# A change to a kernel

A Trainium2 kernel in raw Bass. Each change is traced through the code before it is run; then its result is given, and at the end why.

## The inputs

From the reference program:

~~~python
kernel_name = 'mk_adj_ffn_d2_adj_r2_697c00'
~~~

The reference program's inputs, by name, type and shape:

~~~text
x: float32 [2048, 256]
adj: float32 [2048, 2048]
L0_ffn_gate_w: float32 [64, 256]
L0_ffn_w1: float32 [64, 256, 128]
L0_ffn_w3: float32 [64, 256, 128]
L0_ffn_w2: float32 [64, 128, 256]
L0_ffn_sw1: float32 [256, 256]
L0_ffn_sw3: float32 [256, 256]
L0_ffn_sw2: float32 [256, 256]
L1_gnn_W_sa: float32 [256, 256]
L1_gnn_a_sa: float32 [1, 512]
L1_gnn_W_gcnb: float32 [256, 256]
L1_gnn_b_gcnb: float32 [256]
L1_gnn_Wa: float32 [1, 512]
L1_gnn_ba: float32 [1]
L1_gnn_Wb: float32 [1, 512]
L1_gnn_bb: float32 [1]
L1_ffn_Wg: float32 [256, 8]
L1_ffn_W1: float32 [8, 256, 256]
L1_ffn_b1: float32 [8, 256]
L1_ffn_W2: float32 [8, 256, 256]
L1_ffn_b2: float32 [8, 256]
L1_ffn_gamma: float32 [8, 256]
L1_ffn_beta: float32 [8, 256]
~~~

## The kernel

This version passes the check below. Parts that the changes do not touch are left out, as marked.

~~~python
from contextlib import ExitStack
import concourse.bass as bass
from concourse import mybir
P = 128
N = 2048
D = 256
NT = N // P
DC = D // P
E0, H0, CAP = 64, 128, 512
E1, H1 = 8, 256
TOPK = 2
ROUTE_SCALE = 2.5
EPS = 1e-5
PAIRS = N * TOPK
U = 4
V = 8
T0 = -(-(PAIRS // P + E0 - 1) // U) * U
T1 = PAIRS // P + E1 - 1
# ... lines 19 to 46 left out
def sweep(eng, step, first, lo, hi, last, per, chain=None, links=0):
    for t in range(first, lo):
        step(t, t, 0)
    turns = (hi - lo) // per
    with eng.Fori(0, turns) as i:
        if chain:
            chain.enter(i + 1, links)
        for c in range(lo, lo + per):
            step(per * i + c, c, i)
        if chain:
            chain.leave(turns + 1)
    for t in range(hi, last):
        step(t, t, 0)
def within(t, n):
    return not isinstance(t, int) or 0 <= t < n
def wait(eng, sem, value):
    if not isinstance(value, int) or value > 0:
        eng.wait_ge(sem, value)
def if_more(eng, tiles, rest, sems):
# ... lines 66 to 68 left out
    with eng.Else():
        for signal, value in sems:
            eng.sem_inc(signal, value)
def build(nc, x, adjb, gate, sw13, sw2, moe0, wgnn, wsaT, acol, wab, bab, bgcn, wg1, w1, w2, b1, b2, gamma, beta, out):
    ctx = ExitStack()
    with ctx:
# ... lines 75 to 80 left out
        xn_dram = [dram("xn0_dram", (N, D)), dram("xn1_dram", (N, D))]
        TT = [T0, T1]
# ... lines 83 to 95 left out
        xg = sb("xg", [P, U, D])
# ... lines 97 to 144 left out
        nrm = sb("nrm", [P, 2, P])
        rden = sb("rden", [P, 2])
        srn = sb("srn", [P, NT])
        vab = sb("vab", [P, NT, 2])
        att = sb("att", [P, U, 4])
        spare = rowsQ[:, :, :].rearrange("p t d -> p (t d)")
        lg, sel, rt1 = (spare[:, k * NT * E0:(k + 1) * NT * E0].rearrange("p (t e) -> p t e", e=E0) for k in range(3))
        mx8 = sb("mx8", [P, NT, 8])
        ix8 = sb("ix8", [P, NT, 8], U32)
        ixf = sb("ixf", [P, NT, TOPK])
        onehot = slbc[:, :].rearrange("p (k t e) -> p k t e", k=TOPK, e=E0)
        spare_b = spare[:, 3 * NT * E0:NT * DA].bitcast(BF16)
        cnt = spare_b[:, 0:NT * E0].rearrange("p (t e) -> p t e", e=E0)
        pre = spare_b[:, NT * E0:(2 * NT + 1) * E0].rearrange("p (t e) -> p t e", e=E0)
        tot = sb("tot", [P, 4, E0])
        tot_n = sb("tot_n", [P, E0])
        toti = sb("toti", [P, E0], I32)
        slot = sb("slot", [P, TOPK, NT])
        slot_i = sb("slot_i", [P, TOPK, NT], I32)
        sp_i = sb("sp_i", [P, TOPK, NT], I32)
        sp_f = sb("sp_f", [P, TOPK, NT])
        sq_f = sb("sq_f", [P, TOPK, NT])
        back = sb("back", [P, TOPK, NT], I32)
        wts = sb("wts", [P, TOPK, NT])
        ws = sb("ws", [P, 4, NT])
        et_f = sb("et_f", [P, 1])
        et_i = sb("et_i", [P, 1], I32)
        et_junk = sb("et_junk", [P, E0])
        et_row = [sb("et_row0", [1, T0], I32), sb("et_row1", [1, T1], I32)]
        tiles_i = sb("tiles_i", [1, 1], I32)
        tab = [sb("tab0", [P, T0], I32), sb("tab1", [P, T1], I32)]
        idx_t = sb("idx_t", [P, V, 1], I32)
        tab_f = sb("tab_f", [P, T0])
        tab_n = sb("tab_n", [P, T1])
        pair_tab = sb("pair_tab", [P, T1], I32)
        pair_t = sb("pair_t", [P, V, 1], I32)
        onehot_p = [b[:, :, :].rearrange("p a n -> p (a n)").bitcast(F16)[:, 0:TOPK * N].rearrange("p (k t q) -> p k t q", k=TOPK, q=P)
                    for b in (inc_buf, adj_buf)]
        rows_flat = rowsP[:, :, :].rearrange("p t d -> p (t d)")
        onehot_q = [rows_flat.bitcast(F16)[:, 0:TOPK * NT * T].rearrange("p (k t q) -> p k t q", k=TOPK, q=T) for T in TT]
        backs = [b[:, u, :] for b in (xg, y_sb) for u in range(U)]
        xg1, y1_sb = (adj_buf[:, h, :].rearrange("p (v d) -> p v d", v=V) for h in range(2))
        back4 = [adj_buf[:, 0, :], adj_buf[:, 1, :], w1_rows[:, 0:N], w1_rows[:, N:2 * N]]
        bank = [ctx.enter_context(nc.psum_tensor(f"bank{i}", [P, 512], F32)) for i in range(6)]
        banks67 = ctx.enter_context(nc.psum_tensor("banks67", [P, 1024], F32))
        bank += [banks67[:, 0:512], banks67[:, 512:1024]]
        names = """totals_read halves ln0_done scaled st_y fill_ready filled const_in consts mask_ready count_done nrm_ready head_ready inc_ready adj_free prod_done x1_done
            dve pool_ch stats_ready rstd_ready ln_ready tr_done xts_ready xT_ready proj_done gnn_in
            lg_ready cnt_ready pos_done rt_ready  oh_ready table_done tab_ready et_in sh_h sh_t sh_g sh_y sh_x
            w0_ready slw_ready slbc_done slbc_ready e_neg e_exp e_ready pa_done pe_done at_z at_t o_ready o_t x3_done
            out_done gb_in w12_in pool_passed waits_passed wcol_ready sc_ready proj_used""".split()
        s = {n: sem(n) for n in names}
        x_in = [sem(f"x_in{i}") for i in range(4)]
        adj4_in = [sem(f"adj4_in{i}") for i in range(4)]
        adj_in = [sem(f"adj_in{i}") for i in range(2)]
        xn_out = [sem(f"xn_out{i}") for i in range(2)]
        m = [{n: sem(f"{n}_{l}") for n in "idx_ready tr_done x_ready h_done th_ready g_ready y_done y_ready wt_ready var_ready sd_ready pair_ready".split()}
             for l in range(2)]
        xg_in = [sem(f"xg_in{i}") for i in range(U)]
        xg_more = [sem(f"xg_more{i}") for i in range(U)]
        wm_in = [sem(f"wm_in{i}") for i in range(U)]
        wm_more = [sem(f"wm_more{i}") for i in range(U)]
        y_more = [sem(f"y_more{i}") for i in range(U)]
        y_out = [sem(f"y_out{i}") for i in range(U)]
        back_in = [sem(f"back_in{i}") for i in range(2 * U)]
        back_used = sem("back_used")
        y1_out = [sem(f"y1_out{i}") for i in range(V)]
        xg1_in = [sem(f"xg1_in{i}") for i in range(V)]
        back4_in = [sem(f"back4_in{i}") for i in range(4)]
        block = ctx.enter_context(nc.Block())
        tiled = [a.rearrange("(t p) d -> t p d", p=P) for a in xn_dram]
        y_tiled = [a.rearrange("(t p) d -> t p d", p=P) for a in y_dram]
        CONSTS = 12
        @block.sync
        def _(sp):
            def load_adj(t, dst, signal):
                sp.dma_start(dst, adjb[bass.ds(t, 1), :, :].rearrange("a p n -> (a p) n")).then_inc(signal, 16)
            load_adj(0, adj4[0], adj4_in[0])
            for q in range(4):
                sp.dma_start(xs[:, 4 * q:4 * q + 4, :], x[4 * q * P:(4 * q + 4) * P, :].rearrange("(t p) d -> p t d", p=P)).then_inc(x_in[q], 16)
            for u in range(1, 4):
                load_adj(u, adj4[u], adj4_in[u])
            for dst, src in ((gate_sb[:, :, :], gate), (sw13_sb[:, :, :], sw13), (sw2_sb[:, :, :], sw2),
                             (wc_sb[:, :, 0:D], wgnn[:, :, 0:D]), (wc_sb[:, :, DA:DA + D], wgnn[:, :, D:2 * D]),
                             (wsaT_sb[:, :, :], wsaT), (acol_sb[:, :, :], acol), (wab_sb[:, :, :], wab),
                             (bab_sb[:, :], bab.partition_broadcast(P)), (bgcn_sb[:, :], bgcn.partition_broadcast(P)),
                             (wg1_sb[:, :, :], wg1), (b1_sb[:, :, :], b1),):
                sp.dma_start(dst, src).then_inc(s["const_in"], 16)
            sp.wait_ge(s["fill_ready"], 1)
            with sp.Fori(MAIN // U, T0 // U) as i:
                sp.dma_start(y_dram[0].rearrange("(i u p) d -> i p u d", u=U, p=P)[bass.ds(i, 1), :, :, :].rearrange("a p u d -> (a p) u d"),
                             xg[:, :, :]).then_inc(s["filled"], 16)
            def store_row(layer, t, c):
                half = c % 2
                sp.wait_ge(s["ln_ready"], 2 * NT * layer + t + 1)
                sp.dma_start(tiled[layer][bass.ds(t, 1), :, :].rearrange("a p n -> (a p) n"), xn_t[:, half, :]).then_inc(xn_out[half], 16)
            def loads_and_rows(t, c, i):
                if within(t + 4, NT):
                    sp.wait_ge(s["inc_ready"], t + 1)
                    load_adj(t + 4, adj4[c % 4], adj4_in[c % 4])
                if within(t - 3, NT):
                    store_row(0, t - 3, c - 3)
            sweep(sp, loads_and_rows, 0, 4, NT - 4, NT + 3, 4)
# ... lines 248 to 252 left out
            def load_w(t, u, loads):
                e = sp.value_load(et_row[0][0:1, bass.ds(t, 1)], min_val=0, max_val=E0 - 1)
                sp.dma_start(wm[:, u, :], moe0[bass.ds(e, 1), :, :].rearrange("a p n -> (a p) n")).then_inc(loads[u], 16)
            def store_y(layer, t, u, stores):
                sp.wait_ge(m[layer]["y_ready"], t + 1)
                sp.dma_start(y_tiled[layer][bass.ds(t, 1), :, :].rearrange("a p n -> (a p) n"), y_sb[:, u, :]).then_inc(stores[u], 16)
# ... lines 259 to 274 left out
            sp.wait_ge(s["inc_ready"], NT)
            for half in range(2):
                load_adj(half, adj_buf[:, half, :], adj_in[half])
            def loads_and_rows1(t, c, i):
                if within(t + 2, NT):
# ... lines 280 to 282 left out
                if within(t - 2, NT):
                    store_row(1, t - 2, c - 2)
            sweep(sp, loads_and_rows1, 0, 2, NT - 2, NT, 2)
            sp.wait_ge(s["pe_done"], NT)
            sp.dma_start(gam_bc, gamma.rearrange("e d -> (e d)").partition_broadcast(P).rearrange("p (e d) -> p e d", e=E1)).then_inc(s["gb_in"], 16)
            sp.dma_start(bet_bc, beta.rearrange("e d -> (e d)").partition_broadcast(P).rearrange("p (e d) -> p e d", e=E1)).then_inc(s["gb_in"], 16)
            sp.dma_start(b2_sb, b2.rearrange("(a e) d -> a e d", a=1)).then_inc(s["gb_in"], 16)
            for t in range(NT - 2, NT):
                store_row(1, t, t)
            routed(1)
            for v in range(V):
                sp.wait_ge(y1_out[v], 16 * len(range(v, T1, V)))
            for q in range(4):
                for k in range(TOPK):
                    sp.dma_start(back4[q].rearrange("p (k t d) -> p k t d", k=TOPK, d=D)[:, k],
                                 y_dram[1].rearrange("(k q t p) d -> k q p t d", k=TOPK, q=4, p=P)[k, q]).then_inc(back4_in[q], 16)
            with sp.Fori(0, NT) as i:
                sp.wait_ge(s["x3_done"], NT + i + 1)
                sp.dma_start(out.rearrange("(t p) d -> t p d", p=P)[bass.ds(i, 1), :, :].rearrange("a p n -> (a p) n"),
                             xs[:, bass.ds(i, 1), :].rearrange("p a d -> p (a d)")).then_inc(s["out_done"], 16)
            sp.wait_ge(s["out_done"], 16 * NT)
        @block.gpsimd
        def _(pool):
            own = Chain(pool, s["pool_ch"])
            own.link(pool.memset(ident[:, :], 0.0))
            own.link(pool.memset(tri_b[:, :], 1.0))
            own.link(pool.affine_select(out=ident[:, :], in_=ident[:, :], compare_op=ALU.not_equal, fill=1.0, base=0,
                                        pattern=[[-1, P]], channel_multiplier=1))
            own.link(pool.affine_select(out=tri_b[:, :], in_=tri_b[:, :], compare_op=ALU.is_gt, fill=0.0, base=0,
                                        pattern=[[1, P]], channel_multiplier=-1))
            own.link(pool.memset(ones_b[:, :], 1.0))
            own.link(pool.memset(ones_e[:, :], 1.0))
            own.link(pool.memset(ones_f[:, :], 1.0))
            own.link(pool.iota(iota_e[:, :], pattern=[[1, P]], base=0, channel_multiplier=0, allow_small_or_imprecise_dtypes=True))
            own.link(pool.iota(tile_no[:, :], pattern=[[0, 1]], base=0, channel_multiplier=1, allow_small_or_imprecise_dtypes=True))
            own.link(pool.iota(token_no[:, :], pattern=[[P, NT]], base=1, channel_multiplier=1, allow_small_or_imprecise_dtypes=True))
            own.link(pool.memset(eps_sb[:, :], EPS))
            pool.sem_inc(s["consts"], 1)
            own.link(pool.tensor_copy(iota_h[:, :], iota_e[:, :]))
            pool.tensor_copy(token_h[:, :], token_no[:, :]).then_inc(s["halves"], 1)
            pool.memset(xg[:, :, :], 0.0).then_inc(s["fill_ready"], 1)
            def add_adj(t, u):
                half = u % 2
                pool.wait_ge(s["head_ready"], t + 1)
                pool.tensor_tensor(inc_buf[:, half, :], inc_buf[:, half, :], adj4[u], ALU.add).then_inc(s["inc_ready"], 1)
# ... lines 328 to 341 stand in the diff
                    pool.wait_ge(xn_out[half], 16 * (NT // 2) * (layer + 1))
                for u in range(V if layer else U):
                    gather_rows(layer, u, u, False, xg1_in if layer else xg_in)
                if layer == 0:
                    with pool.Fori(1, MAIN // U) as i:
                        for u in range(U):
# ... lines 348 to 354 stand in the diff
                                        in_=y1_sb[:, u, :], in_offset=None,
                                        bounds_check=PAIRS - 1, oob_is_err=False).then_inc(y1_out[u], 16)
            def gather_results():
                for u in range(U):
                    pool.wait_ge(y_out[u], 16 * (MAIN // U))
                n = 0
                for t in range(NT):
                    for k in range(TOPK):
                        if n >= 2 * U:
                            pool.wait_ge(back_used, n - 2 * U + 1)
                        pool.indirect_dma_start(out=backs[n % (2 * U)], out_offset=None, in_=y_dram[0],
                                                in_offset=bass.IndirectOffsetOnAxis(ap=back[:, k, t:t + 1], axis=0)).then_inc(back_in[n % (2 * U)], 16)
                        n += 1
            pool.wait_ge(s["filled"], 16 * (T0 - MAIN) // U)
            gather_tiles(0)
            def gather_more():
                with pool.Fori(MAIN // U, T0 // U) as i:
                    for u in range(U):
                        gather_rows(0, U * i + u, u, True, xg_more)
                for q in y_more:
                    pool.wait_ge(q, 16 * (T0 - MAIN) // U)
            pool.wait_ge(s["rt_ready"], 1)
            pool.wait_ge(m[0]["tr_done"], MAIN)
            if_more(pool, tiles_i[0:1, 0:1], gather_more, [(m[0]["idx_ready"], T0 - MAIN), (s["pool_passed"], T0 - MAIN)])
            gather_results()
            gather_tiles(1)
# ... lines 381 to 387 stand in the diff
        @block.scalar
        def _(act):
            act.wait_ge(s["consts"], 1)
            def sqrt_var(n):
                act.wait_ge(s["stats_ready"], n)
                act.activation(rstd[:, :], mv[:, :, 1], ACT.Sqrt, bias=eps_sb[:, 0:1]).then_inc(s["rstd_ready"], 1)
            def sqrt_count(t, half, reused):
                act.wait_ge(s["count_done"], t + 1)
                if reused:
                    wait(act, s["head_ready"], t - 1)
                act.activation(nrm[:, half, :], bank[half][:, 0:P], ACT.Sqrt).then_inc(s["nrm_ready"], 1)
            def sqrt_row(g, c):
                act.wait_ge(s["stats_ready"], g + 2)
                act.activation(rsl[:, c % 2:c % 2 + 1], mvl[:, c % 2, 1:2], ACT.Sqrt, bias=eps_sb[:, 0:1]).then_inc(s["rstd_ready"], 1)
            def copy_T(g, t, half, full):
                act.wait_ge(s["tr_done"], g + 2)
                wait(act, s["proj_done"], g)
                src = bank[4 + half][:, 0:D].rearrange("p (c n) -> p c n", c=DC)
                if full:
                    act.activation(xT[:, :, bass.ds(t * P, P)], src, ACT.Copy)
                act.activation(xT_t[:, half, :, :], src, ACT.Copy).then_inc(s["xts_ready"], 1)
            act.sem_inc(s["proj_done"], 1)
            def aggregation_step(t, c, i):
                if within(t + 1, NT):
                    sqrt_count(t + 1, (c + 1) % 2, c >= 1)
                if within(t - 2, NT):
                    sqrt_row(t - 2, c)
                if within(t - 4, NT):
                    copy_T(t - 4, t - 4, c % 2, True)
            sqrt_count(0, 0, False)
            sqrt_var(1)
            sweep(act, aggregation_step, 0, 6, NT - 2, NT + 4, 2)
            act.dma_start(w1_sb[:, :, :], w1.rearrange("e p n -> p e n")).then_inc(s["w12_in"], 16)
            act.dma_start(w2_sb[:, :, :], w2.rearrange("e p n -> p e n")).then_inc(s["w12_in"], 16)
            act.wait_ge(s["proj_done"], NT + 1)
            act.activation(lg[:, 0:NT // 2, :], bank[6][:, :].rearrange("p (t e) -> p t e", e=E0), ACT.Copy).then_inc(s["lg_ready"], 1)
            act.activation(lg[:, NT // 2:NT, :], bank[7][:, :].rearrange("p (t e) -> p t e", e=E0), ACT.Copy).then_inc(s["lg_ready"], 1)
            act.wait_ge(s["sc_ready"], 1)
            act.activation(ws[:, 0:2, :], mx8[:, :, 0:TOPK].rearrange("p t k -> p k t"), ACT.Exp, scale=-1.0).then_inc(s["w0_ready"], 1)
            def shared_tanh(c):
                for h in range(2):
                    act.wait_ge(s["sh_h"], 2 * c + h + 1)
                    if c:
                        act.wait_ge(s["sh_g"], 2 * (c - 1) + h + 1)
# ... lines 432 to 434 left out
            def copy_x(layer, t, half, reused):
                act.wait_ge(m[layer]["tr_done"], t + 1)
                if reused:
                    act.wait_ge(m[layer]["h_done"], t - 1)
                act.activation(xT_t[:, half, :, :], bank[half][:, 0:D].rearrange("p (c n) -> p c n", c=DC), ACT.Copy).then_inc(m[layer]["x_ready"], 1)
            def tanh_z(t, half, reused):
                act.wait_ge(m[0]["h_done"], t + 1)
                if reused:
                    wait(act, m[0]["g_ready"], t - 1)
# ... lines 444 to 493 left out
            def gates(t, half):
                act.wait_ge(s["pa_done"], t + 1)
                wait(act, s["o_ready"], t)
                for k in range(2):
                    act.activation(att[:, half, k:k + 1], bank[2 + half][:, D + k:D + k + 1], ACT.Tanh, scale=0.5,
                                   bias=vab[:, bass.ds(t, 1), k]).then_inc(s["at_t"], 1)
            def tanh_o(t, half):
                act.wait_ge(s["o_ready"], t + 1)
                wait(act, s["x3_done"], t)
# ... lines 503 to 505 left out
            def attention_step(t, c, i):
                if within(t + 2, NT):
                    exp_e(t + 2)
                if within(t - 3, NT):
                    copy_T(2 * NT + t - 3, t - 3, (c + 1) % 2, False)
                if within(t, NT):
                    gates(t, c % 2)
                    tanh_o(t, c % 2)
                if within(t - 1, NT):
                    sqrt_row(2 * NT + t - 1, c - 1)
            sweep(act, attention_step, 0, 4, NT - 2, NT + 3, 2)
# ... lines 517 to 520 left out
            def copy_w1(t, half, reused):
                e = act.value_load(et_row[1][0:1, bass.ds(t, 1)], min_val=0, max_val=E1 - 1)
                if reused:
                    act.wait_ge(m[1]["h_done"], t - 1)
                act.activation(w1_t[:, half, :], w1_sb[:, bass.ds(e, 1), :].rearrange("p a n -> p (a n)"), ACT.Copy).then_inc(m[1]["wt_ready"], 1)
            def relu_h(t, half, reused):
                e = act.value_load(et_row[1][0:1, bass.ds(t, 1)], min_val=0, max_val=E1 - 1)
                act.wait_ge(m[1]["h_done"], t + 1)
                if reused:
                    wait(act, m[1]["y_done"], t - 1)
                for c in range(DC):
                    act.activation(g_t[:, half, c, :], bank[2 + half][:, c * P:(c + 1) * P], ACT.Relu,
                                   bias=b1_sb[:, bass.ds(e, 1), c]).then_inc(m[1]["g_ready"], 1)
# ... lines 534 to 537 left out
            act.wait_ge(s["const_in"], 16 * CONSTS)
# ... lines 539 to 541 left out
            def expert_step1(t, c, i):
                if within(t + 1, T1):
                    copy_w1(t + 1, (c + 1) % 2, c >= 1)
                    copy_x(1, t + 1, (c + 1) % 2, c >= 1)
                if within(t, T1):
                    relu_h(t, c % 2, True)
                if within(t - 3, T1):
                    sd_y(t - 3, (c - 3) % U)
            sweep(act, expert_step1, 0, 4, T1 // V * V - 4, T1 + 3, V)
        @block.vector
        def _(dve):
            own = Chain(dve, s["dve"])
            link = own.link
            dve.sem_inc(s["tr_done"], 1)
            dve.wait_ge(s["consts"], 1)
            def normalise(dst, t):
                return dve.tensor_scalar(dst, xs[:, t, :], mv[:, t, 0:1], rstd[:, t:t + 1], ALU.subtract, ALU.mult)
            def mask_adj(t, turn, u):
                dve.wait_ge(adj4_in[u], 16 * turn + 16)
                wait(dve, s["count_done"], t - 1)
                dve.tensor_scalar(mask[:, u % 2, :], adj4[u], 0.0, None, ALU.is_gt).then_inc(s["mask_ready"], 1)
# ... lines 563 to 572 left out
            def heads(t, u, reused):
                half = u % 2
                dve.wait_ge(s["nrm_ready"], t + 1)
                if reused:
                    wait(dve, s["prod_done"], t - 1)
                link(dve.tensor_scalar(nrm[:, half, :], nrm[:, half, :], 1e-12, None, ALU.max))
                link(dve.reciprocal(nrm[:, half, :], nrm[:, half, :]))
                dve.scalar_tensor_tensor(out=inc_buf[:, half, :].rearrange("p (t i) -> p t i", i=P),
                                         in0=adj4[u].rearrange("p (t i) -> p t i", i=P), scalar=0.0,
                                         in1=nrm[:, half, :].unsqueeze(1).to_broadcast([P, NT, P]),
                                         op0=ALU.is_gt, op1=ALU.mult).then_inc(s["head_ready"], 1)
            def passed():
                dve.sem_inc(s["waits_passed"], 1)
            def statistics(t, half):
                passed()
                link(dve.bn_stats(st6l[:, half, :], xs[:, bass.ds(t, 1), :].rearrange("p a d -> p (a d)")))
                passed()
                dve.bn_aggr(mvl[:, half, :], st6l[:, half, :]).then_inc(s["stats_ready"], 1)
            def normalise_row(g, layer, t, c):
# ... lines 592 to 594 left out
                wait(dve, s["tr_done"], g)
                wait(dve, xn_out[half], 16 * (NT // 2) * layer + 8 * (t - half))
                dve.tensor_scalar(xn_t[:, half, :], xs[:, bass.ds(t, 1), :].rearrange("p a d -> p (a d)"), mvl[:, half, 0:1], rsl[:, half:half + 1],
                                  ALU.subtract, ALU.mult).then_inc(s["ln_ready"], 1)
            def finish_rows(t, half):
                dve.wait_ge(s["prod_done"], t + 1)
                link(dve.reciprocal(rden[:, half:half + 1], bank[2 + half][:, D:D + 1]))
                row = xs[:, bass.ds(t, 1), :].rearrange("p a d -> p (a d)")
                dve.scalar_tensor_tensor(out=row, in0=bank[2 + half][:, 0:D], scalar=rden[:, half:half + 1], in1=row,
                                         op0=ALU.mult, op1=ALU.add).then_inc(s["x1_done"], 1)
                dve.wait_ge(s["x1_done"], t + 1)
# ... lines 606 to 612 left out
            last.then_inc(s["ln0_done"], 1)
            heads(1, 1, False)
            mask_adj(2, 0, 2)
            def aggregation_step(t, c, i):
                if within(t, NT):
                    heads(t, c % 4, True)
                if within(t + 1, NT):
                    mask_adj(t + 1, i + (c + 1) // 4, (c + 1) % 4)
                if within(t - 2, NT):
                    finish_rows(t - 2, c % 2)
                if within(t - 3, NT):
                    normalise_row(t - 3, 0, t - 3, c - 3)
            sweep(dve, aggregation_step, 2, 6, NT - 2, NT + 3, 4, own, 20)
            def choose(layer):
                E, T = (E0, T0) if layer == 0 else (E1, T1)
# ... lines 628 to 635 left out
                dve.sem_inc(s["sc_ready"], 1)
# ... lines 637 to 640 left out
                for k in range(TOPK):
                    last = dve.tensor_tensor(oh[:, k], iota_e[:, 0:E].unsqueeze(1).to_broadcast([P, NT, E]),
# ... lines 643 to 648 left out
                dve.sem_inc(s["cnt_ready"], 1)
            def weigh(layer):
                E = E1 if layer else E0
                dve.wait_ge(s["pos_done"], layer + 1)
                dve.tensor_copy(tot_n[:, 0:E], bank[5][:, 256:256 + E]).then_inc(s["totals_read"], 1)
                dve.wait_ge(s["w0_ready"], layer + 1)
                if layer == 0:
# ... lines 656 to 660 left out
                    for k in range(TOPK):
                        last = dve.scalar_tensor_tensor(out=wts[:, k, :], in0=ws[:, k, :], scalar=ROUTE_SCALE, in1=ws[:, 3, :], op0=ALU.mult, op1=ALU.mult)
# ... lines 663 to 667 left out
            def count_tiles(layer):
                E = E1 if layer else E0
                dve.wait_ge(s["totals_read"], layer + 1)
# ... lines 671 to 686 left out
            def place(layer):
                E = E1 if layer else E0
                oh = onehot[:, :, :, 0:E]
                if layer == 0:
# ... lines 691 to 695 left out
                    for b in range(2):
                        pos = bank[6 + b][:, :].rearrange("p (t e) -> p t e", e=E)
                        h = slice(b * NT // 2, (b + 1) * NT // 2)
                        last = dve.tensor_tensor(rt1[:, h, :], rt1[:, h, :], pos, ALU.add)
# ... lines 700 to 713 left out
            def onehots(layer):
                T = TT[layer]
                dve.wait_ge(s["halves"], 1)
                for k in range(TOPK):
                    last = dve.tensor_tensor(onehot_q[layer][:, k], iota_h[:, 0:T].unsqueeze(1).to_broadcast([P, NT, T]),
# ... lines 719 to 722 left out
                    dve.tensor_tensor(onehot_p[layer][:, k], iota_h[:, :].unsqueeze(1).to_broadcast([P, NT, P]),
                                      sp_h[:, k, :].unsqueeze(2).to_broadcast([P, NT, P]), ALU.is_equal).then_inc(s["oh_ready"], 1)
                if layer == 0:
                    link(dve.tensor_scalar(sq_f[:, :, :], slot[:, :, :], DROPPED, None, ALU.is_lt))
                    link(dve.tensor_tensor(slot[:, :, :], slot[:, :, :], sq_f[:, :, :], ALU.mult))
                    link(dve.tensor_tensor(wts[:, :, :], wts[:, :, :], sq_f[:, :, :], ALU.mult))
                    link(dve.tensor_copy(back[:, :, :], slot[:, :, :]))
            def keep_table(layer):
                dve.wait_ge(s["table_done"], layer + 1)
                T = TT[layer]
                link(dve.tensor_copy(tab_f[:, 0:T], bank[6][:, 0:T]))
                link(dve.scalar_tensor_tensor(out=tab_f[:, 0:T], in0=tab_f[:, 0:T], scalar=-1.0, in1=bank[6][:, T0:T0 + T], op0=ALU.add, op1=ALU.add))
                link(dve.tensor_copy(tab[layer][:, :], tab_f[:, 0:T]))
                link(dve.tensor_scalar(tab[layer][:, :], tab[layer][:, :], N - 1, None, ALU.bitwise_and))
                if layer:
                    link(dve.tensor_scalar(tab_n[:, :], tab_f[:, 0:T], 0.0, NOWHERE, ALU.is_lt, ALU.mult))
                    link(dve.tensor_tensor(tab_n[:, :], tab_n[:, :], tab_f[:, 0:T], ALU.add))
                    link(dve.tensor_scalar(tab_f[:, 0:T], bank[6][:, T0:T0 + T], 0.0, float(N), ALU.is_gt, ALU.mult))
                    link(dve.tensor_tensor(tab_n[:, :], tab_n[:, :], tab_f[:, 0:T], ALU.add))
                    link(dve.tensor_copy(pair_tab[:, :], tab_n[:, :]))
                else:
                    link(dve.memset(rowsP[:, :, D:DA], 1.0))
                dve.sem_inc(s["tab_ready"], 1)
            choose(0)
            def shared_gates(c):
                for h in range(2):
                    dve.wait_ge(s["sh_t"], 2 * c + h + 1)
                    link(dve.scalar_tensor_tensor(out=sav[:, h, :], in0=sth[:, h, :], scalar=1.0, in1=bank[2 * h][:, :], op0=ALU.add, op1=ALU.mult))
                    if c:
                        dve.wait_ge(s["sh_y"], 4 * c)
                    dve.scalar_tensor_tensor(out=sg[:, h, :], in0=bank[2 * h + 1][:, :], scalar=0.5, in1=sav[:, h, :],
                                             op0=ALU.mult, op1=ALU.mult).then_inc(s["sh_g"], 1)
            def shared_add(t):
                dve.wait_ge(s["sh_y"], t + 1)
                dve.tensor_tensor(xs[:, t, :], bank[4 + t % 2][:, 0:D], xs[:, t, :], ALU.add).then_inc(s["sh_x"], 1)
            shared_gates(0)
            weigh(0)
            shared_add(0)
            shared_add(1)
            count_tiles(0)
            shared_add(2)
            shared_add(3)
            place(0)
            shared_gates(1)
# ... lines 767 to 776 stand in the diff
                if reused:
                    wait(dve, m[0]["y_done"], t - 1)
                dve.scalar_tensor_tensor(out=g_t[:, half, 0, :], in0=bank[2 + half][:, P:2 * P], scalar=0.5, in1=av[:, half, 0:P],
                                         op0=ALU.mult, op1=ALU.mult).then_inc(m[0]["g_ready"], 1)
            def copy_y(stores, t, u, turn):
                dve.wait_ge(m[0]["y_done"], t + 1)
                wait(dve, stores[u], 16 * turn)
                dve.tensor_copy(y_sb[:, u, :], bank[4 + u % 2][:, 0:D]).then_inc(m[0]["y_ready"], 1)
            def gated(first, n):
                stores = y_more if first else y_out
                gate_h(first, 0, first > 0)
                gate_h(first + 1, 1, first > 0)
                copy_y(stores, first, 0, 0)
                gate_h(first + 2, 0, True)
                copy_y(stores, first + 1, 1, 0)
                turns = (n - 4) // U
                def step(t, u, turn):
                    gate_h(t, u % 2, True)
                    copy_y(stores, t - 1, (u - 1) % U, turn)
                def some(i):
                    for j in range(U):
                        step(first + U * i + 3 + j, (3 + j) % U, i + (j >= 2))
                rolled(dve, turns, some, own, U)
                for t in range(first + U * turns + 3, first + n):
                    gate_h(t, t % 2, True)
                    copy_y(stores, t - 1, (t - 1) % U, (t - 1 - first) // U)
                copy_y(stores, first + n - 1, (n - 1) % U, (n - 1) // U)
            gated(0, MAIN)
            dve.wait_ge(s["rt_ready"], 1)
            for q in y_out:
                dve.wait_ge(q, 16 * MAIN // U)
            if_more(dve, tiles_i[0:1, 0:1], lambda: gated(MAIN, T0 - MAIN),
                    [(m[0]["g_ready"], T0 - MAIN), (m[0]["y_ready"], T0 - MAIN), (s["dve"], T0 - MAIN)])
            shared_gates(3)
            dve.wait_ge(s["const_in"], 16 * CONSTS)
            dve.wait_ge(s["wcol_ready"], DC)
            link(dve.tensor_copy(slw[:, :, :], wc_sb[:, :, D:D + 1].to_broadcast([P, DC, P])))
            link(dve.tensor_copy(wc_sb[:, :, DA + D:2 * DA], wab_sb[:, :, 0:2]))
            link(dve.tensor_copy(wv_sb[:, :, :], wab_sb[:, :, 2:4]))
            link(dve.tensor_scalar(half_bab[:, :], bab_sb[:, :], 0.5, None, ALU.mult))
            dve.sem_inc(s["gnn_in"], 1)
            def combine(t):
                for k in range(TOPK):
                    n = TOPK * t + k
# ... lines 821 to 824 left out
            def norm_t(t):
                dve.wait_ge(s["rstd_ready"], 1 + NT + t + 1)
                link(dve.reciprocal(rstd[:, t:t + 1], rstd[:, t:t + 1]))
                dve.wait_ge(s["tr_done"], NT + t)
# ... lines 829 to 844 left out
            def exponents(t):
                v = lambda a: a.rearrange("p (t i) -> p t i", i=P)
                link(dve.tensor_tensor(v(negs[:, :]), slbc[:, bass.ds(t * P, P)].unsqueeze(1).to_broadcast([P, NT, P]),
                                       srn[:, :].unsqueeze(2).to_broadcast([P, NT, P]), ALU.add))
                dve.scalar_tensor_tensor(out=negs[:, :], in0=negs[:, :], scalar=0.01, in1=negs[:, :], op0=ALU.mult, op1=ALU.min).then_inc(s["e_neg"], 1)
            def attention(t, turn, half, reused):
                dve.wait_ge(s["e_exp"], t + 1)
                dve.wait_ge(adj_in[half], 16 * turn + 16)
                if reused:
# ... lines 854 to 866 left out
                dve.scalar_tensor_tensor(out=av[:, half, :], in0=bank[half][:, 0:D], scalar=att[:, half, 2:3], in1=av[:, half, :],
                                         op0=ALU.mult, op1=ALU.add).then_inc(s["o_ready"], 1)
            def add_nodes(t, half):
                dve.wait_ge(s["o_t"], t + 1)
                row = xs[:, bass.ds(t, 1), :].rearrange("p a d -> p (a d)")
                link(dve.scalar_tensor_tensor(out=row, in0=th[:, half, :], scalar=0.5, in1=row, op0=ALU.mult, op1=ALU.add))
                dve.tensor_scalar(row, row, 0.5, None, ALU.add).then_inc(s["x3_done"], 1)
                dve.wait_ge(s["x3_done"], t + 1)
                statistics(t, half)
            dve.wait_ge(s["slbc_ready"], 4)
            exponents(0)
            attention(0, 0, 0, False)
            exponents(1)
            attention(1, 0, 1, False)
            exponents(2)
            finish_nodes(0, 0)
            def attention_step(t, c, i):
                if within(t + 1, NT):
                    attention(t + 1, i + (c + 1) // 2, (c + 1) % 2, True)
                if within(t + 2, NT):
                    exponents(t + 2)
                if within(t - 1, NT):
                    add_nodes(t - 1, (c - 1) % 2)
                if within(t - 2, NT):
                    normalise_row(2 * NT + t - 2, 1, t - 2, c)
                if within(t, NT):
                    finish_nodes(t, c % 2)
            sweep(dve, attention_step, 1, 3, NT - 3, NT + 2, 2, own, 20)
            choose(1)
            weigh(1)
            count_tiles(1)
            place(1)
            onehots(1)
            keep_table(1)
            dve.wait_ge(s["et_in"], 32)
            dve.wait_ge(s["gb_in"], 48)
            def expert_step1(t, c, i):
                u, w, v = c % U, (c - 2) % U, (c - 2) % V
                if within(t - 2, T1):
                    e = dve.value_load(et_row[1][0:1, bass.ds(t - 2, 1)], min_val=0, max_val=E1 - 1)
                    dve.wait_ge(m[1]["sd_ready"], t - 1)
                    link(dve.reciprocal(att[:, w, 1:2], att[:, w, 0:1]))
                    wait(dve, y1_out[v], 16 * (i + (c - 2) // V))
                    normed = dve.tensor_scalar(y1_sb[:, v, :], bank[4 + w][:, 0:D], mvl[:, w, 0:1], att[:, w, 1:2], ALU.subtract, ALU.mult)
# ... lines 911 to 916 stand in the diff
                    dve.bn_stats(st6l[:, c % 2, :], bank[4 + u][:, 0:D]).then_inc(s["st_y"], 1)
                if within(t - 2, T1):
                    dve.wait_ge(s["scaled"], t - 1)
                    dve.tensor_tensor(y1_sb[:, v, :], y1_sb[:, v, :], bet_bc[:, bass.ds(e, 1), :].rearrange("p a d -> p (a d)"), ALU.add).then_inc(m[1]["y_ready"], 1)
                if within(t, T1):
# ... lines 922 to 928 stand in the diff
                for k in range(TOPK):
                    for j in range(4):
                        t = 4 * q + j
                        last = dve.scalar_tensor_tensor(out=xs[:, t, :], in0=rows[:, k, j, :], scalar=wts[:, k, t:t + 1], in1=xs[:, t, :],
                                                        op0=ALU.mult, op1=ALU.add)
                        if k:
                            last.then_inc(s["x3_done"], 1)
                    if k == 0:
                        link(last)
        @block.tensor
        def _(pe):
            pe.wait_ge(s["consts"], 1)
            def count(t, half, reused):
                pe.wait_ge(s["mask_ready"], t + 1)
                if reused:
                    pe.wait_ge(s["nrm_ready"], t - 1)
                for j in range(NT):
                    last = pe.matmul(bank[half][:, 0:P], ones_b[:, :], mask[:, half, j * P:(j + 1) * P], start=(j == 0), stop=(j == NT - 1))
                last.then_inc(s["count_done"], 1)
            def product(ready, t, half, lhs, rhs, cols, dst, done):
                pe.wait_ge(ready, t + 1)
                for j in range(NT):
                    last = pe.matmul(dst[:, 0:cols], lhs[:, half, j * P:(j + 1) * P], rhs[:, j, 0:cols], start=(j == 0), stop=(j == NT - 1))
                last.then_inc(done, 1)
            def aggregate(t, half, reused):
                if reused:
                    wait(pe, s["x1_done"], t - 1)
                product(s["inc_ready"], t, half, inc_buf, rowsP, D + 1, bank[2 + half], s["prod_done"])
            count(0, 0, False)
            count(1, 1, False)
            pe.wait_ge(s["const_in"], 16 * CONSTS)
            pe.wait_ge(s["ln0_done"], 1)
            aggregate(0, 0, False)
            def transposes(g, half):
                pe.wait_ge(s["ln_ready"], g + 1)
                for c in range(DC):
                    last = pe.transpose(bank[4 + half][:, c * P:(c + 1) * P], xn_t[:, half, c * P:(c + 1) * P], ident[:, :])
                last.then_inc(s["tr_done"], 1)
            def logits(phase, t, half, w, dst):
                g = NT * phase + t
                pe.wait_ge(s["xts_ready"], g + 1)
                for c in range(DC):
                    last = pe.matmul(dst, xT_t[:, half, c, :], w[:, c, :], start=(c == 0), stop=(c == DC - 1))
                last.then_inc(s["proj_done"], 1)
            def aggregation_step(t, c, i):
                if within(t + 1, NT):
                    count(t + 1, (c + 1) % 2, c >= 1)
                if within(t, NT):
                    aggregate(t, c % 2, True)
                if within(t - 3, NT):
                    transposes(t - 3, (c - 3) % 2)
                if within(t - 4, NT):
                    logits(0, t - 4, c % 2, gate_sb, banks67[:, bass.ds((t - 4) * E0, E0)])
            sweep(pe, aggregation_step, 1, 5, NT - 1, NT + 4, 2)
# ... lines 983 to 1015 left out
            for c in range(3):
# ... lines 1017 to 1022 left out
                if c == 0:
                    pe.wait_ge(s["totals_read"], 1)
# ... lines 1025 to 1030 left out
            def tr_x(layer, loads, rows, t, half, turn, reused):
                pe.wait_ge(loads, 16 * turn + 16)
                if reused:
                    wait(pe, m[layer]["x_ready"], t - 1)
                for c in range(DC):
                    last = pe.transpose(bank[half][:, c * P:(c + 1) * P], rows[:, c * P:(c + 1) * P], ident[:, :])
                last.then_inc(m[layer]["tr_done"], 1)
            def hidden0(loads, t, u, turn, reused):
# ... lines 1039 to 1041 left out
                if reused:
                    wait(pe, m[0]["g_ready"], t - 1)
# ... lines 1044 to 1054 left out
            def tr_x0(loads, t, u, turn, reused):
                tr_x(0, loads[u], xg[:, u, :], t, u % 2, turn, reused)
            def experts0(first, n):
                later, b = first > 0, first // U
                loads, weights = (xg_more, wm_more) if later else (xg_in, wm_in)
# ... lines 1060 to 1082 left out
            if_more(pe, tiles_i[0:1, 0:1], lambda: experts0(MAIN, T0 - MAIN),
                    [(m[0][q], T0 - MAIN) for q in ("tr_done", "h_done", "y_done")])
# ... lines 1085 to 1122 left out
            def attend(t, turn, half, reused):
                if reused:
# ... lines 1125 to 1130 left out
            def attention_step(t, c, i):
                if within(t, NT):
                    attend(t, i + c // 2, c % 2, c >= 2)
                if within(t - 2, NT):
                    transposes(2 * NT + t - 2, c % 2)
                if within(t - 3, NT):
                    logits(2, t - 3, (c - 3) % 2, wg1_sb, bank[6][:, bass.ds((t - 3) * E1, E1)])
            sweep(pe, attention_step, 0, 4, NT, NT + 3, 2)
            positions(1, E1, [bank[7]], bank[5])
            fill_table(1)
            def hidden1(t, u, reused):
# ... lines 1142 to 1144 left out
                if reused:
                    wait(pe, m[1]["g_ready"], 2 * t - 2)
# ... lines 1147 to 1151 left out
            def down1(t, u):
                half = u % 2
                e = pe.value_load(et_row[1][0:1, bass.ds(t, 1)], min_val=0, max_val=E1 - 1)
                pe.wait_ge(m[1]["g_ready"], 2 * t + 2)
                if not isinstance(t, int) or t >= U:
                    wait(pe, m[1]["y_ready"], t - U + 1)
                for k in range(DC):
                    pe.matmul(bank[4 + u][:, 0:D], g_t[:, half, k, :], w2_sb[:, bass.ds(e, 1), k * D:(k + 1) * D].rearrange("p a d -> p (a d)"), start=(k == 0), stop=False)
                pe.matmul(bank[4 + u][:, 0:D], ones_f[0:1, :], b2_sb[0:1, bass.ds(e, 1), :].rearrange("p a d -> p (a d)"), start=False, stop=True).then_inc(m[1]["y_done"], 1)
# ... lines 1161 to 1163 left out
            def expert_step1(t, c, i):
                if within(t + 1, T1):
                    tr_x(1, xg1_in[(c + 1) % V], xg1[:, (c + 1) % V, :], t + 1, (c + 1) % 2, i + (c + 1) // V, c >= 1)
                if within(t, T1):
                    hidden1(t, c % U, c >= 2)
                if within(t - 1, T1):
                    down1(t - 1, (c - 1) % U)
            sweep(pe, expert_step1, -1, V - 1, T1 // V * V - 1, T1 + 1, V)
def kernel(x, adj, L0_ffn_gate_w, L0_ffn_w1, L0_ffn_w3, L0_ffn_w2, L0_ffn_sw1, L0_ffn_sw3, L0_ffn_sw2, L1_gnn_W_sa, L1_gnn_a_sa,
# ... lines 1173 to 1185 left out
    columns = np.concatenate([wa[:, :D], wb[:, :D], wa[:, D:], wb[:, D:]], axis=0).T
    arrays = {
# ... lines 1188 to 1190 left out
        "sw13": np.concatenate([chunked(L0_ffn_sw1), chunked(L0_ffn_sw3)], axis=2),
        "sw2": chunked(L0_ffn_sw2),
        "moe0": np.concatenate([per_expert(L0_ffn_w1), per_expert(L0_ffn_w3), per_expert(L0_ffn_w2)], axis=2),
        "wgnn": np.concatenate([chunked(L1_gnn_W_sa), chunked(L1_gnn_W_gcnb)], axis=2),
# ... lines 1195 to 1214 left out
~~~

## The check

Each version is built for the chip and then run in the instruction-level simulator with its race detector on. The run must end, and the outputs must be finite and agree with the reference within bounds. A version can fail by a data race, a semaphore race, a deadlock, NaN or inf, wrong values, a read of memory that it has not written, or a refusal by the build. The simulator fills memory that was never written with NaN and refuses most reads of bytes that still belong to an earlier tile.

## Change 1, to the kernel above

~~~diff
--- before.py
+++ after.py
@@ -328,14 +328,16 @@
             with pool.Fori(0, NT // 4) as i:
                 for u in range(4):
                     add_adj(4 * i + u, u)
-            def gather_rows(layer, t, u, wait, signals=xg_in):
-                if wait:
-                    pool.wait_ge(m[layer]["tr_done"], t - (V if layer else U) + 1)
+            def gather(layer, u, signals):
+                pool.indirect_dma_start(out=(xg1 if layer else xg)[:, u, :], out_offset=None, in_=xn_dram[layer],
+                                        in_offset=bass.IndirectOffsetOnAxis(ap=idx_t[:, u, 0:1], axis=0)).then_inc(signals[u], 16)
+            def gather_rows(layer, t, u, reused, signals=xg_in):
+                if reused:
+                    pool.wait_ge(m[layer]["tr_done"], t - U + 1)
                 pool.tensor_copy(idx_t[:, u, :], tab[layer][:, bass.ds(t, 1)]).then_inc(m[layer]["idx_ready"], 1)
                 pool.wait_ge(m[layer]["idx_ready"], t + 1)
                 pool.sem_inc(s["pool_passed"], 1)
-                pool.indirect_dma_start(out=(xg1 if layer else xg)[:, u, :], out_offset=None, in_=xn_dram[layer],
-                                        in_offset=bass.IndirectOffsetOnAxis(ap=idx_t[:, u, 0:1], axis=0)).then_inc(signals[u], 16)
+                gather(layer, u, signals)
             def gather_tiles(layer):
                 pool.wait_ge(s["tab_ready"], layer + 1)
                 for half in range(2):
@@ -348,7 +350,6 @@
                             gather_rows(layer, U * i + u, u, True)
             def scatter_results(t, u):
                 pool.wait_ge(m[1]["y_ready"], t + 1)
-                pool.tensor_copy(pair_t[:, u, :], pair_tab[:, bass.ds(t, 1)]).then_inc(m[1]["pair_ready"], 1)
                 pool.wait_ge(m[1]["pair_ready"], t + 1)
                 pool.sem_inc(s["pool_passed"], 1)
                 pool.indirect_dma_start(out=y_dram[1], out_offset=bass.IndirectOffsetOnAxis(ap=pair_t[:, u, 0:1], axis=0),
@@ -381,7 +382,9 @@
             LAG = 8
             def expert_step1(t, c, i):
                 if within(t, T1):
-                    gather_rows(1, t, c % V, True, xg1_in)
+                    pool.wait_ge(m[1]["idx_ready"], t + 1)
+                    pool.sem_inc(s["pool_passed"], 1)
+                    gather(1, c % V, xg1_in)
                 if within(t - LAG, T1):
                     scatter_results(t - LAG, (c - LAG) % V)
             sweep(pool, expert_step1, V, V, T1 // V * V, T1 + LAG, V)
@@ -767,10 +770,10 @@
             for t in range(4, 8):
                 shared_add(t)
             onehots(0)
+            keep_table(0)
             shared_gates(2)
             for t in range(8, 12):
                 shared_add(t)
-            keep_table(0)
             def gate_h(t, half, reused):
                 dve.wait_ge(m[0]["th_ready"], t + 1)
                 link(dve.scalar_tensor_tensor(out=av[:, half, 0:P], in0=th[:, half, 0:P], scalar=1.0, in1=bank[2 + half][:, 0:P], op0=ALU.add, op1=ALU.mult))
@@ -911,6 +914,7 @@
                     link(normed)
                     scaled = dve.tensor_tensor(y1_sb[:, v, :], y1_sb[:, v, :], gam_bc[:, bass.ds(e, 1), :].rearrange("p a d -> p (a d)"), ALU.mult)
                     scaled.then_inc(s["scaled"], 1)
+                    dve.tensor_copy(pair_t[:, v, :], pair_tab[:, bass.ds(t - 2, 1)]).then_inc(m[1]["pair_ready"], 1)
                 if within(t, T1):
                     dve.wait_ge(m[1]["y_done"], t + 1)
                     passed()
@@ -922,7 +926,9 @@
                     dve.wait_ge(s["st_y"], t + 1)
                     passed()
                     dve.bn_aggr(mvl[:, u, :], st6l[:, c % 2, :]).then_inc(m[1]["var_ready"], 1)
-            sweep(dve, expert_step1, 0, V + 2, T1 // V * V + 2, T1 + 2, V, own, 2 * V)
+                if within(t + V, T1) and within(t, T1):
+                    dve.tensor_copy(idx_t[:, c % V, :], tab[1][:, bass.ds(t + V, 1)]).then_inc(m[1]["idx_ready"], 1)
+            sweep(dve, expert_step1, 0, V + 2, V + 2 + (T1 - 2 * V - 2) // V * V, T1 + 2, V, own, 2 * V)
             for q in range(4):
                 dve.wait_ge(back4_in[q], 16 * TOPK)
                 rows = back4[q].rearrange("p (k t d) -> p k t d", k=TOPK, d=D)
~~~

### Trace

1. Hunks in diff order.
   - Pool, `gather` split out. `gather_rows` takes `reused` and, if it is True, waits `tr_done` at `t - U + 1` in either layer. Touches `idx_t`, `xg`, `xg1`, `idx_ready`.
   - `scatter_results` loses its Pool copy into `pair_t`, the increment of `pair_ready` included.
   - Pool `expert_step1`: no copy into `idx_t` any more. It waits `m[1]["idx_ready"]` at t + 1, then gathers; the explicit `tr_done` wait goes.
   - Vector: `keep_table(0)` moves ahead of `shared_gates(2)` and `shared_add(8..11)`. Touches bank[6], `tab[0]`, `rowsP`.
   - Vector `expert_step1`: new copy into `pair_t` slot v with `pair_ready`.
   - Vector: new copy of `tab[1]` column t + V into `idx_t` slot c % V with `idx_ready`; the sweep bounds change.

2. Constants. PAIRS = 4096, T0 = 96, T1 = 32 + 7 = 39, V = 8, U = 4. The Vector sweep was 0, 10, 34, 41. It is now 0, 10, 10 + (39 - 18) // 8 * 8 = 26, 41. Two turns cover t = 10..25, and the tail is 26..40.
   In the loop t + V reaches 33, below 39. In the unrolled parts the copy is made for t = 0..9 and 26..30. That is 31 copies, for tiles 8..38, and with eight Pool copies it makes 39. Pool waits up to 39, so the total is right.
   Links per turn are still a reciprocal and `normed`, 2 × 8 = 16 = `2 * V`; the new copies are not linked.

3. Is the layer-0 reuse wait changed? `gather_rows` with `reused` True is now called only from the two layer-0 loops, where the old expression also gave U. Layer 1 calls it only with False, for u = 0..7. Nothing changes there.

4. Does dropping the `tr_done` wait let a layer-1 gather overwrite `xg1` too early? For tile 8, Pool waits `idx_ready` at 9. The ninth increment is meant to be Vector's at t = 0, which follows `dve.wait_ge(m[1]["y_done"], t + 1)`. `y_done` of tile 0 needs `g_ready`, then `h_done`, `x_ready` and `tr_done` of tile 0, and `tr_x` first waits `xg1_in[0]`. So slot 0 of `xg1` has been read and the gather that read slot 0 of `idx_t` has ended. At t = 12 the same chain serves tile 20 in slot 4. Overwriting is covered as long as the increments counted are the intended ones.

5. `pair_t`. Vector writes slot v after `wait(dve, y1_out[v], 16 * (i + (c - 2) // V))`. For t = 10 the tile is 8, v = 0 and the value is 16, so the scatter of tile 0 has completed and no longer reads `pair_t` slot 0. For t = 2 the value is 0 and the slot has no earlier reader. `pair_ready` has one incrementing engine, Vector, and Pool waits t + 1. The tail t = 40, tile 38, v = 6, waits 16 × 4 = 64: tiles 6, 14, 22, 30. This closes.

6. Can the moved code deadlock across engines in the expert loop? Pool step t gathers tile t, then scatters t - 8. The gather needs Vector step t - 8, which waits on the scatter of tile t - 18, issued at Pool step t - 10. That is earlier, so there is no cycle.

7. `keep_table(0)` now waits `table_done` before `shared_gates(2)`. The tensor engine's order around `fill_table(0)` and the third shared chunk is in lines 983 to 1030, left out. If the table fill stood behind work needing `sh_g` of chunk 2, the two would block each other; the printed lines do not show it. In data terms the `table_done` wait still stands ahead of the reads of bank[6] and the memset of `rowsP`, so no new printed overlap follows.

8. Now who increments `m[1]["idx_ready"]`? Two engines: Pool for tiles 0..7 through `pool.tensor_copy(idx_t[:, u, :], ...).then_inc(m[layer]["idx_ready"], 1)`, and Vector for the rest. Pool waits between its own: `pool.wait_ge(m[layer]["idx_ready"], t + 1)` for t = 0..7. Is Vector's first increment ordered after Pool's eighth, or after Pool's wait for 8?
   Vector's first one, at t = 0, needs `st_y` and `y_done` at 1. The tensor sweep starts at -1: t = -1 runs `tr_x` of tile 0; t = 0 runs `tr_x` of 1 and `hidden1(0)`; t = 1 runs `tr_x` of 2, `hidden1(1)`, `down1(0)`. So `y_done` = 1 requires `xg1_in[0..2]`, the gathers of tiles 0, 1 and 2. Tiles 3..7 are required by nothing on that path.

9. Run that schedule. Pool has done copies 0..2 (`idx_ready` = 3) and issued gathers 0..2, and is slow in the copy for u = 3. The gathers land, the tensor engine reaches `down1(0)`, Vector passes `y_done` ≥ 1, finishes the statistics and copies column 8 into slot 0, making `idx_ready` 4. Pool's wait for 4 is now met while its copy into slot 3 may be unfinished. The same holds for waits of 5..8.
   The Trainium skill on GPSIMD says a following Pool instruction is not held back by completion of the one before, only by a wait on its semaphore, so that wait is what protects the index read. Slots 4..7 were never written in layer 0, which uses only u < 4.

10. Could another Vector wait close it? Before its loop Vector waits `et_in` 32 and `gb_in` 48. `gb_in` comes from SP loads behind `pe_done`; `et_in` is raised in left-out lines, where the routing rows are loaded, and its name points to no gather of tiles 3..7. `relu_h` and `copy_x` on Scalar run one tile ahead, so they need tile 1 for tile 0, weaker than step 8. `pool_passed` is incremented beside each gather, but no printed line waits on it. The old version had Pool alone incrementing `idx_ready` for layer 1, so each count there named one copy; that no longer holds.

11. Other legality. The new Vector operands are int32 SBUF columns of width 1, `idx_t`, `tab[1]`, `pair_t`, `pair_tab`, which Vector may read and write. `tab[1]` and `pair_tab` are written in `keep_table(1)` on the same engine through linked instructions.

12. Weighing. The shared count on `idx_ready` is unordered in the printed code on every run as a matter of ordering, even if timing usually lets Pool finish its eight copies first. The detector should report that Pool's waits for 4..8 can be met by Vector's increment. An index column read before its copy is finished is a possible consequence and would show only on unlucky timing. The moved `keep_table(0)` is a lesser, undecided risk of a hang. The forecast is a semaphore race.

Verdict before the run: it fails with a semaphore race (chance of passing: 17 in 100).

### Result

The version failed with a semaphore race.

~~~text
SemaphoreRace: DVE (I-5054) increments semaphore 186:idx_ready_1 from 8 to 9 and is not ordered after Pool (I-1079)'s wait for it >= 4, which can be met by Pool (I-1077) (incremented it to 4) and also by this update: on hardware the wait may pass after either.
~~~

## Trying a fix

Step 8 found this: DVE (I-5054) is Vector's first new `idx_t` copy, raising `idx_ready_1` from 8 to 9, and Pool (I-1079) is the wait for 4, after I-1077 made it 4. Vector needs an order after Pool's eight increments before its first.

~~~diff
--- before.py
+++ after.py
@@ -904,4 +904,5 @@
             dve.wait_ge(s["et_in"], 32)
             dve.wait_ge(s["gb_in"], 48)
+            dve.wait_ge(m[1]["idx_ready"], V)
             def expert_step1(t, c, i):
                 u, w, v = c % U, (c - 2) % U, (c - 2) % V
~~~

Before Vector's first increment only Pool's eight copies can make the count 8, so Vector's updates follow every increment that Pool's waits for 1 to 8 count. Later increments come from Vector alone. Pool's first eight gathers need nothing from Vector's expert loop, so the wait adds no cycle. Slot reuse and the 39 increments stay as traced. The remaining risk is a fault hidden later in the run; the reported update lies well past the moved `keep_table(0)`. Chance of passing: 87 in 100.

The patched version passed the check.

The passing run confirms that waiting for `idx_ready` at 8 before Vector's expert loop removes the reported race and brings no deadlock in the simulator; the patched version was not run on a chip. It cures the fault and keeps every part of the change. The wait stands earlier than it must: Vector's statistics of tile 0 also wait for Pool's eight copies, though only its first `idx_t` copy needs to. `pair_ready` needs no such wait, since Vector alone raises it.

## Why change 1 failed

The rule is this: a wait for at least a count is unsafe if an update that it did not mean to count can meet it and is ordered neither after the wait nor after the increments that it counted. Before the change Pool alone raised layer 1's `idx_ready`, so each count named one copy.

On the chip a wrong result is not shown: the GPSIMD page of the Trainium skill says that consecutive Pool instructions are not held back by completion, but it does not say whether a gather can read its index column before the column is written. It would also need a Pool much slower than the tensor and Vector chain; it was not run.

The trace in hindsight. Steps 8 and 9 decided it, and the first wait they name as exposed is the one reported. Recounted: 10 + 16 + 5 = 31 Vector copies for tiles 8 to 38, sweep bound 26, 16 links per turn, 64 for tile 38; all hold. Step 7 rested on left-out lines; the patched version keeps the moved `keep_table(0)`, so the possible hang does not occur in the simulator. Step 10 took `et_in` from its name, a guess that the message bears out. It is wrong that `relu_h` runs one tile ahead: Scalar's `expert_step1` calls `copy_x(1, t + 1, ...)` and then `relu_h(t, ...)`, so only `copy_x` does. The conclusion stands, since `relu_h` of tile 0 comes after `copy_x` of tile 1.

To carry over. When a producer's later iterations move to another engine but keep raising the same semaphore, check each wait that the old engine's own increments are meant to meet: the new engine's first increment must be ordered after that wait, or after the increments that it counts.
